# A change to a kernel

A Trainium2 kernel in raw Bass for eight cores. Each change is traced through the code before it is run; then its result is given, and at the end why.

## The inputs

The reference program's inputs, by name, type and shape, before any split over the cores:

~~~text
L0_attn_x: float32 [8, 2048, 1024]
L0_attn_Wq: float32 [1024, 1024]
L0_attn_Wk: float32 [1024, 1024]
L0_attn_Wv: float32 [1024, 1024]
L0_attn_Wo: float32 [1024, 1024]
L0_attn_Wd: float32 [1, 1024]
L0_attn_bd: float32 [1]
L0_attn_out_scale: float32 [1]
L0_ffn_kernel: float32 [1024, 1024]
L0_ffn_bias: float32 [1024]
L0_ffn_a: float32 [1024, 16]
L0_ffn_b: float32 [16, 1024]
L1_attn_W_write: float32 [1024, 1024]
L1_attn_W_read: float32 [1024, 1024]
L1_attn_decay: float32 []
L1_attn_log_alpha: float32 []
L1_ffn_W1: float32 [4096, 1024]
L1_ffn_b1: float32 [4096]
L1_ffn_W2: float32 [1024, 4096]
L1_ffn_b2: float32 [1024]
~~~

## The kernel

This version passes the check below. Parts that the changes do not touch are left out, as marked.

~~~python
import numpy as np
import ml_dtypes
import concourse.bass as bass
import concourse.mybir as mybir
from concourse.bass_utils import run_bass_kernel_spmd
F32 = mybir.dt.float32
BF16 = mybir.dt.bfloat16
FP8 = mybir.dt.float8e4
AF = mybir.ActivationFunctionType
ALU = mybir.AluOpType
AX = mybir.AxisListType
D = 1024
T = 2048
NC8 = 8
NT = 4
TS = 512
NCH = 16
DFF = 4096
NF = 32
CH = 2064
PAD = 16
# ... lines 22 to 24 left out
EPS_BN = 1.0e-5
EPS_LD = 1.0e-8
S_RX, S_CT, S_B1, S_IN = 0, 16, 80, 112
S_N = 128
class Queue:
    def __init__(self, nc, ctx, name):
        cm = nc.semaphore("s_" + name)
        self.sem = cm.__enter__()
        ctx.append(cm)
        self.count = 0
        self.prog = []
    def do(self, fn, *after):
        self.count += 1
        self.prog.append((after, fn, self.sem, 1))
        return (self.sem, self.count)
    def quiet(self, fn, *after):
        self.prog.append((after, fn, None, 0))
    def emit(self, eng):
        seen = {}
        for after, fn, sem, inc in self.prog:
            for tok in after:
                if tok is None:
                    continue
                s, v = tok
# ... lines 49 to 51 left out
            inst = fn(eng)
            if inst is not None and inc:
                inst.then_inc(sem, inc)
class Chan:
    def __init__(self, nc, ctx, name):
        cm = nc.semaphore("d_" + name)
        self.sem = cm.__enter__()
        ctx.append(cm)
        self.count = 0
    def dma(self, q, dst, src, *after, **kw):
        self.count += 16
        q.prog.append((after, lambda e: e.dma_start(dst, src, **kw), self.sem, 16))
        return (self.sem, self.count)
def build_nc():
    nc = bass.Bass("TRN2", target_bir_lowering=False)
    ctx = []
    def din(name, shape, dt=F32):
        return nc.dram_tensor(name, shape, dt, kind="ExternalInput").ap()
    x_in = din("x", [T, D])
    Wq = din("Wq", [D, D])
    Wk = din("Wk", [D, D])
    Wv = din("Wv", [D, D])
    WoT = din("WoT", [D, D])
    Wd = din("Wd", [1, D])
    kern = din("kern", [D, D])
    b0_in = din("b0", [1, D])
    aT_in = din("aT", [16, D])
    bm_in = din("bm", [16, D])
    Ww = din("Ww", [D, D])
    WrT = din("WrT", [D, D])
    W1T = din("W1T", [D, DFF])
    W2T = din("W2T", [DFF, D])
    b2_in = din("b2", [1, D])
    small_in = din("small", [128, S_N])
    tabF = din("tabF", [128, 2048])
    negT = din("negT", [128, 1024], BF16)
    ident_in = din("ident", [128, 128], BF16)
    out = nc.dram_tensor("out", [T, D], F32, kind="ExternalOutput").ap()
    res_d = nc.dram_tensor("res_d", [T, D], F32, kind="Internal").ap()
    bnc = nc.dram_tensor("bnc", [1, 16], F32, kind="Internal").ap()
    def sb(name, shape, dt):
        cm = nc.sbuf_tensor(name, shape, dt)
        h = cm.__enter__()
        ctx.append(cm)
        return h
    def chan(name):
        return Chan(nc, ctx, name)
    XN = sb("XN", [128, NC8 * CH], BF16)
    V = sb("V", [128, NCH * 1024], BF16)
    R = [sb(f"R{k}", [128, 8192], BF16) for k in range(6)]
    P = sb("P", [128, NCH * 512], BF16)
    XR = sb("XR", [128, 4096], F32)
    ident = sb("identS", [128, 128], BF16)
    MS = sb("MS", [128, 512], F32)
    CV = sb("CV", [128, 512], F32)
    b2r = sb("b2r", [128, 1024], F32)
    xnat = sb("xnat", [128, 2048], BF16)
    small = sb("smallS", [128, S_N], F32)
    col = sb("col", [128, 208], F32)
    A8 = sb("A8", [128, 1024], FP8)
# ... lines 112 to 129 stand in the diff
        pb.append(cm.__enter__())
        ctx.append(cm)
    pbB = [b.ap().bitcast(BF16) for b in pb]
    pe = Queue(nc, ctx, "pe")
    dve = Queue(nc, ctx, "dve")
    act = Queue(nc, ctx, "act")
    pool = Queue(nc, ctx, "pool")
    sp = Queue(nc, ctx, "sp")
    ncol = [0]
    def cols(n=1):
        a = ncol[0]
        ncol[0] += n
        assert ncol[0] <= 208
        return col[:, a:a + n]
    c_eps, c_eld, c_mh = cols(), cols(), cols()
    st = [cols(12) for _ in range(2)]
    mv = [cols(2) for _ in range(3)]
    lnv = [cols() for _ in range(3)]
    rs = [cols() for _ in range(3)]
    r1 = [cols() for _ in range(3)]
    nm = [cols() for _ in range(3)]
# ... lines 151 to 157 stand in the diff
    gs, gsr = cols(2), cols(2)
    thr, nthr = cols(2), cols(2)
    eg, gam, lg, alp = cols(), cols(), cols(), cols()
    rx = cols(16)
    osc = small[:, S_IN + 1:S_IN + 2]
    ldb_t = cols(16)
    def ps_ring():
        freed = [None] * 8
        nxt = [0]
        def take():
            b = nxt[0]
            nxt[0] = (b + 1) % 8
            return b
        return freed, take
    freed, take = ps_ring()
    def group(b, pairs, osl=None, before=None, firsts=None):
        n = len(pairs)
        tok = None
        for k, pr in enumerate(pairs):
            lhs, rhs = pr[0], pr[1]
            toks = list(pr[2:])
            if k == 0:
                toks += [freed[b]]
                if before is not None:
                    toks += list(before)
            o = pb[b][:, :] if osl is None else pb[b][:, 0:osl]
            fn = (lambda t, o=o, lhs=lhs, rhs=rhs, f=(k == 0), l=(k == n - 1):
                  t.matmul(o, lhs, rhs, start=f, stop=l))
            if k == n - 1:
                tok = pe.do(fn, *toks)
            else:
                pe.quiet(fn, *toks)
        return tok
    def xn(dc, t0, n):
        a = dc * CH + PAD + t0
        return XN[:, a:a + n]
    def xkey(dc, i):
        a = dc * CH + PAD - 1 + 128 * i
        return XN[:, a:a + 128]
    ch_c = [chan(f"c{k}") for k in range(9)]
    t_small = ch_c[0].dma(act, small[:, :], small_in)
    t_ident = ch_c[1].dma(act, ident[:, :], ident_in)
    dve.quiet(lambda v: v.memset(c_eps, EPS_LN))
    dve.quiet(lambda v: v.memset(c_eld, EPS_LD))
    t_cst = dve.do(lambda v: v.memset(c_mh, -0.5))
    t_z = None
    for dc in range(NC8):
        t_z = dve.do(lambda v, dc=dc: v.memset(XN[:, dc * CH:dc * CH + PAD], 0.0))
    def rows(w, k, n=1):
        if n == 1:
            return bass.AP(w.tensor, k * 128 * D, [[D, 128], [1, D]])
        return bass.AP(w.tensor, k * 128 * D, [[D, 128], [128 * D, n], [1, D]])
    ch_v = [chan(f"wv{k}") for k in range(8)]
    ch_o = [chan(f"wo{k}") for k in range(8)]
    t_v, t_o = [], []
    for k in range(8):
        t_v.append(ch_v[k].dma(pool, R[0][:, k * 1024:(k + 1) * 1024], rows(Wv, k)))
        t_o.append(ch_o[k].dma(pool, R[1][:, k * 1024:(k + 1) * 1024], rows(WoT, k)))
# ... lines 216 to 223 stand in the diff
    seq = [0]
    def ln_stats(buf, *after):
        n = seq[0]
        seq[0] += 1
        a, b = n % 2, n % 3
        ta = dve.do(lambda v: v.bn_stats(st[a][:, 0:6], buf[:, 0:512]), st_free[a], after[0])
        tb = dve.do(lambda v: v.bn_stats(st[a][:, 6:12], buf[:, 512:1024]), after[-1])
        tc = dve.do(lambda v: v.bn_aggr(mv[b], st[a]), ta, tb)
        st_free[a] = tc
        td = act.do(lambda s: s.activation(lnv[b], mv[b][:, 1:2], AF.Ln, bias=c_eps), tc, t_cst)
        te = act.do(lambda s: s.activation(rs[b], lnv[b], AF.Exp, scale=-0.5), td)
        return n, b, tc, te
    def ln_norm(h, buf):
        n, b, tc, te = h
        o = xna[n % 2]
        tok = dve.do(lambda v: v.tensor_scalar(o, buf, mv[b][:, 0:1], rs[b], ALU.subtract, ALU.mult),
                     te, *nat_free[n % 2])
        return tok
    def ln_turn(h, tok):
        n = h[0]
        o = xna[n % 2]
        b = take()
        t = None
        for dc in range(NC8):
            fn = (lambda p, dc=dc: p.transpose(pbB[b][:, dc * 128:(dc + 1) * 128],
                                               o[:, dc * 128:(dc + 1) * 128], ident[:, :]))
            if dc == 0:
                pe.quiet(fn, tok, freed[b], t_ident)
            elif dc < 7:
                pe.quiet(fn)
            else:
                t = pe.do(fn)
        nat_free[n % 2] = (t,)
        return b, t
    XN3 = XN.ap().rearrange("p (a c) -> p a c", a=NC8)
    def ln_land(bt, c, eng):
        b, t = bt
        tok = eng.do(lambda v: (v.copy if eng is act else v.tensor_copy)(
            XN3[:, :, PAD + 128 * c:PAD + 128 * c + 128],
            pbB[b].rearrange("p (a c) -> p a c", a=NC8)), t, t_z)
        freed[b] = tok
        return tok
    Wvo = R[2]
    def ev_act_scale(o, b, scale, tok, *after):
        t = act.do(lambda s: s.activation(o, pb[b][:, :], AF.Copy, scale=scale), tok, *after)
        freed[b] = t
        return t
    def ev_act(o, b, tok, *after, n=512):
        t = act.do(lambda s: s.copy(o, pb[b][:, 0:n]), tok, *after)
        freed[b] = t
        return t
    banks = [take() for _ in range(8)]
    vo_done = [None] * 8
    for k in range(8):
        for dc in range(8):
            fn = (lambda t, k=k, dc=dc: t.matmul(
                pb[banks[dc]][:, :], R[0][:, k * 1024 + dc * 128:k * 1024 + (dc + 1) * 128],
                R[1][:, k * 1024:k * 1024 + 512], start=(k == 0), stop=(k == 7)))
            if k == 7:
                vo_done[dc] = pe.do(fn, t_v[k], t_o[k])
            else:
                pe.quiet(fn, t_v[k], t_o[k])
    wvo_tok = [None] * 16
    for dc in range(8):
        wvo_tok[2 * dc] = ev_act_scale(Wvo[:, dc * 1024:dc * 1024 + 512], banks[dc], osc, vo_done[dc], t_small)
    def vo_second(dc):
        b = take()
        tok = group(b, [(R[0][:, k * 1024 + dc * 128:k * 1024 + (dc + 1) * 128],
                         R[1][:, k * 1024 + 512:k * 1024 + 1024]) for k in range(8)])
        wvo_tok[2 * dc + 1] = ev_act_scale(Wvo[:, dc * 1024 + 512:dc * 1024 + 1024], b, osc, tok)
        return tok
    xn_tok = [None] * NCH
    h0 = [None] * NCH
    nrm = [None] * NCH
    lgt = [None] * NCH
    x_tok = [None] * NCH
    wd_tok = [None]
    def x_load(c):
        gate = t_o[6] if c == 0 else None
        x_tok[c] = ch_x[c % 4].dma(sp, xr[c % 4], bass.AP(x_in.tensor, c * 128 * D, [[D, 128], [1, D]]),
                                   xr_free[c % 4], gate)
    def ln0_a(c):
        h0[c] = ln_stats(xr[c % 4], x_tok[c])
    def ln0_b(c):
        nrm[c] = ln_norm(h0[c], xr[c % 4])
        xr_free[c % 4] = nrm[c]
        o = xna[h0[c][0] % 2]
        lgt[c] = dve.do(lambda v: v.scalar_tensor_tensor(
            wdj, o, 1.0, wdr, ALU.mult, ALU.mult, accum_out=logit[:, c:c + 1]),
            wd_tok[0], nrm[c], lgt[c - 1] if c else None)
        if c + 4 < NCH:
            x_load(c + 4)
    def ln0_c(c):
        bt = ln_turn(h0[c], nrm[c])
        nat_free[h0[c][0] % 2] += (lgt[c],)
        xn_tok[c] = ln_land(bt, c, act)
# ... lines 320 to 333 stand in the diff
        if dc == 1:
            ln0_a(0)
        if dc == 2:
            ln0_a(1)
            ln0_b(0)
        if dc == 3:
            ln0_a(2)
            ln0_b(1)
        if dc == 5:
            ln0_c(0)
        if dc == 6:
            ln0_a(3)
            ln0_b(2)
    ln0_c(1)
    vtok = [[None, None] for _ in range(NCH)]
    def vproj(c, W, wt):
        for hf in range(2):
            b = take()
            prs = []
            for dc in range(NC8):
                prs.append((xn(dc, 128 * c, 128), W[:, dc * 1024 + hf * 512:dc * 1024 + hf * 512 + 512],
                            wt[2 * dc + hf]) + ((xn_tok[c],) if dc == 0 else ()))
            tok = group(b, prs)
            vtok[c][hf] = ev_act(V[:, c * 1024 + hf * 512:c * 1024 + hf * 512 + 512], b, tok)
        return tok
    for c in range(NCH):
        if c + 4 < NCH:
            ln0_a(c + 4)
        if c + 3 < NCH:
            ln0_b(c + 3)
# ... lines 364 to 379 stand in the diff
    t1 = dve.do(lambda v: v.reduce_max(wmx[:, 4:5], wmx[:, 0:4], axis=AX.X), t1)
    t1 = pool.do(lambda g: g.tensor_reduce(wmr[0:1, :], wmx[:, 4:5], axis=AX.C, op=ALU.max), t1)
    ch_bn = chan("bn")
    t1 = ch_bn.dma(pool, bnc[0:1, 0:1], wmr[0:1, :], t1)
    t1 = ch_bn.dma(pool, wmr, bass.AP(bnc.tensor, 0, [[0, 128], [1, 1]]), t1)
    t1 = dve.do(lambda v: v.tensor_scalar_mul(s0, wmr, 1.0 / 7.0), t1)
    t_r0 = dve.do(lambda v: v.reciprocal(r0, s0), t1)
    t_kq = []
# ... lines 388 to 413 stand in the diff
        b = take()
# ... lines 415 to 470 stand in the diff
    def thr_scale():
        t1 = pool.do(lambda g: g.tensor_scalar(gsr, gsr, 1.0 / (DFF * D), EPS_BN, ALU.mult, ALU.add), t_thr[0])
        pool.quiet(lambda g: g.tensor_scalar(thr, gsr, 0.5, None, ALU.mult), t1)
        t_thr[0] = pool.do(lambda g: g.tensor_scalar(nthr, gsr, -0.5, None, ALU.mult))
    mk_free = [None] * 3
    mk_tok = {}
    p_tok = [None] * NCH
    sgrp = [(j, i) for j in range(NT) for i in range(4 * j, NCH)]
    def mask_make(n):
        if n >= len(sgrp):
            return
        j, i = sgrp[n]
        k = i - 4 * j
        m = n % 3
        if k < 4:
            w = 128 * (k + 1)
            u0 = 384 - 128 * k
            t1 = dve.do(lambda v: v.scalar_tensor_tensor(
                mask[m][:, 0:w], DT[:, u0:u0 + w], ld[:, i:i + 1], NG[:, u0:u0 + w], ALU.mult, ALU.add),
                t_ld, t_tab, t_ng, mk_free[m])
            mk_tok[n] = act.do(lambda s: s.activation(mask[m][:, 0:w], mask[m][:, 0:w], AF.Exp), t1)
        else:
# ... lines 493 to 506 stand in the diff
                P[:, i * 512:i * 512 + w], pb[b][:, 0:w], mask[m][:, 0:w], ALU.mult), tok, mk_tok[n])
            mk_free[m] = t3
# ... lines 509 to 535 stand in the diff
    def out0(c):
        bs = [take(), take()]
        m = c % 4
        n_s = NCH - c
        seqs = []
        for hf in range(2):
            for d in range(8):
                seqs.append((hf, xn(d, 128 * c, 128), Wf[:, d * 1024 + hf * 512:d * 1024 + hf * 512 + 512],
                             (wf_tok[2 * d + hf],)))
            for i in range(c, NCH):
                seqs.append((hf, P[:, i * 512 + 128 * m:i * 512 + 128 * m + 128],
                             V[:, i * 1024 + hf * 512:i * 1024 + hf * 512 + 512], (p_tok[i], vtok[i][hf])))
        tot = 8 + n_s
        cnt = [0, 0]
        toks = [None, None]
        for hf, lhs, rhs, af in seqs:
            f, l = cnt[hf] == 0, cnt[hf] == tot - 1
            cnt[hf] += 1
            af = af + ((freed[bs[hf]],) if f else ())
            fn = (lambda t, hf=hf, lhs=lhs, rhs=rhs, f=f, l=l:
                  t.matmul(pb[bs[hf]][:, :], lhs, rhs, start=f, stop=l))
            if l:
                toks[hf] = pe.do(fn, *af)
            else:
                pe.quiet(fn, *af)
        buf = rbuf[c]
        te = []
        for hf in range(2):
            t = dve.do(lambda v, hf=hf: v.tensor_tensor(
                buf[:, hf * 512:hf * 512 + 512], pb[bs[hf]][:, :], buf[:, hf * 512:hf * 512 + 512], ALU.add),
                toks[hf], xb_tok[c])
            freed[bs[hf]] = t
            te.append(t)
        h = ln_stats(buf, te[0], te[1])
        b = h[1]
        ta = dve.do(lambda v: v.tensor_scalar_add(r1[b], rs[b], 1.0), h[3])
# ... lines 572 to 601 stand in the diff
            return
        q_n[0] += 1
        s = order[u]
        if u < 32:
            fb, dc = divmod(u, 8)
            src = bass.AP(W1T.tensor, 128 * dc * DFF + fb * 1024, [[DFF, 128], [1, 1024]])
            dst = w1q(fb, dc, 0, 1024)
            e = 0
        else:
            fc = u - 32
            src = rows(W2T, fc)
            dst = w2q(fc, 0, 1024)
            e = 1
        t = ch_g[s].dma(sp, stage[s], src, stage_free[s])
        a = u % 2
        ta = dve.do(lambda v: v.tensor_scalar(A8s[a], stage[s], nthr[:, e:e + 1], None, ALU.is_lt, saturate=False),
                    t, q_a[a], t_thr[0])
        return (u, s, a, e, dst, ta)
    def quant_land(hq, *after):
        u, s, a, e, dst, ta = hq
        tb = dve.do(lambda v: v.scalar_tensor_tensor(
            dst, stage[s], thr[:, e:e + 1], A8s[a], ALU.is_gt, ALU.subtract, saturate=False), ta, *after)
        q_a[a] = tb
        stage_free[s] = tb
        if u < 32:
            w1_tok[u // 8] = tb
        else:
            w2_tok[u - 32] = tb
    q_open = []
    def quant(n, *after):
        for _ in range(n):
            hq = quant_unit()
            if hq is not None:
                q_open.append(hq)
# ... lines 636 to 740 stand in the diff
        b = take()
        prs = [(w1q(fb, dc, f0, 128), xn(dc, TS * j, TS)) for dc in range(8)]
        prs[0] = prs[0] + (w1_tok[fb],)
        tok = group(b, prs)
        t = act.do(lambda s: s.activation(hid(fc), pb[b][:, :], AF.Relu,
                                          bias=small[:, S_B1 + fc:S_B1 + fc + 1]), tok)
# ... lines 747 to 805 stand in the diff
            pe.emit(t)
        @blk.vector
        def _(v):
            dve.emit(v)
        @blk.scalar
        def _(s):
            act.emit(s)
        @blk.gpsimd
        def _(g):
            pool.emit(g)
        @blk.sync
        def _(s):
            sp.emit(s)
    for cm in reversed(ctx):
        cm.__exit__(None, None, None)
    return nc
def _tables():
# ... lines 823 to 833 left out
    small = np.zeros((128, S_N), dtype=f)
    for m in range(16):
        small[:, S_RX + m] = 128 * (m + 1) - 1 - np.arange(128)
    for j in range(4):
        for i in range(16):
            small[:, S_CT + 16 * j + i] = 128 * i - 512 * j - 1
    return tab, neg.astype(ml_dtypes.bfloat16), small
def kernel(L0_attn_x, L0_attn_Wq, L0_attn_Wk, L0_attn_Wv, L0_attn_Wo,
# ... lines 842 to 849 left out
    tab, neg, small = _tables()
    small[:, S_B1:S_B1 + 32] = np.asarray(L1_ffn_b1, dtype=f).reshape(32, 128).T
    for k, v in enumerate((L0_attn_bd, L0_attn_out_scale, L1_attn_decay, L1_attn_log_alpha)):
        small[:, S_IN + k] = np.asarray(v, dtype=f).reshape(-1)[0]
    shared = {
        "Wq": c(L0_attn_Wq),
        "Wk": c(L0_attn_Wk),
        "Wv": c(L0_attn_Wv),
        "WoT": c(np.asarray(L0_attn_Wo).T),
        "Wd": c(np.asarray(L0_attn_Wd).reshape(1, D)),
        "kern": c(L0_ffn_kernel),
        "b0": c(np.asarray(L0_ffn_bias).reshape(1, D)),
        "aT": c(np.asarray(L0_ffn_a).T),
        "bm": c(L0_ffn_b),
        "Ww": c(L1_attn_W_write),
        "WrT": c(np.asarray(L1_attn_W_read).T),
        "W1T": c(np.asarray(L1_ffn_W1).T),
        "W2T": c(np.asarray(L1_ffn_W2).T),
        "b2": c(np.asarray(L1_ffn_b2).reshape(1, D)),
        "small": small,
        "tabF": tab,
        "negT": neg,
# ... lines 872 to 875 left out
    for ci in range(n):
        m = dict(shared)
        m["x"] = np.ascontiguousarray(x[ci])
        in_maps.append(m)
    nc = build_nc()
    res = run_bass_kernel_spmd(nc, in_maps, core_ids=list(range(n)))
    out = np.stack([np.asarray(r["out"]) for r in res.results], axis=0)
    return out.astype(np.float32)
~~~

## The check

Each version is built for the chip and then run in the instruction-level simulator with its race detector on. The run must end, and the outputs must be finite and agree with the reference within bounds. A version can fail by a data race, a semaphore race, a deadlock, NaN or inf, wrong values, a read of memory that it has not written, or a refusal by the build. The simulator fills memory that was never written with NaN and refuses most reads of bytes that still belong to an earlier tile.

## Change 1, to the kernel above

~~~diff
--- before.py
+++ after.py
@@ -112,18 +112,22 @@
     Rf = [r.ap().bitcast(F32) for r in R]
     R8 = [r.ap().bitcast(FP8) for r in R]
     PF = P.ap().bitcast(F32)
-    mask = [Rf[3][:, 512 * k:512 * k + 512] for k in range(3)]
-    Bc = Rf[3][:, 1536:2048]
-    DT = Rf[3][:, 2048:2560]
-    b0r = Rf[3][:, 2560:3584]
-    NG = R[3][:, 7168:7680]
+    mask = [Rf[0][:, 512 * k:512 * k + 512] for k in range(3)]
+    Bc = Rf[0][:, 1536:2048]
+    DT = Rf[0][:, 2048:2560]
+    b0r = Rf[0][:, 2560:3584]
+    NG = R[0][:, 7168:7680]
     A8b = sb("A8b", [128, 1024], FP8)
     A8s = [A8[:, :], A8b[:, :]]
     wdr = PF[:, 0:1024]
     wdj = P[:, 6144:7168]
-    aTs = P[0:16, 2048:3072]
-    bms = P[0:16, 3072:4096]
-    g_sb = [R[4][:, 0:4096], R[4][:, 4096:8192]]
+    aTs = xnat[0:16, 0:1024]
+    bms = xnat[0:16, 1024:2048]
+    g_sb = R[1][:, 0:4096]
+    slot4 = [Rf[3][:, 1024 * k:1024 * k + 1024] for k in range(4)]
+    slot4 += [Rf[4][:, 1024 * k:1024 * k + 1024] for k in range(4)]
+    rbuf = [slot4[c % 6] for c in range(NCH)]
+    st_slot = [slot4[6], slot4[7], Rf[1][:, 2048:3072], Rf[1][:, 3072:4096]]
     pb = []
     for k in range(8):
         cm = nc.psum_tensor(f"pb{k}", [128, 512], F32)
@@ -151,7 +155,7 @@
     logit = cols(16)
     ldt = cols(16)
     ld = cols(16)
-    wsum = cols(32)
+    wsum = small[:, S_CT:S_CT + 64]
     wmx = cols(5)
     wmr = cols()
     r0, s0 = cols(), cols()
@@ -216,8 +220,7 @@
     xr = [XR[:, 1024 * k:1024 * k + 1024] for k in range(4)]
     xna = [xnat[:, 0:1024], xnat[:, 1024:2048]]
     ch_x = [chan(f"x{k}") for k in range(4)]
-    ch_xp = [chan(f"xp{k}") for k in range(4)]
-    ch_rs = [chan(f"rs{k}") for k in range(4)]
+    ch_ys = [chan(f"ys{k}") for k in range(6)]
     xr_free = [None] * 4
     nat_free = [()] * 2
     st_free = [None] * 2
@@ -320,14 +323,11 @@
     for c in range(4):
         x_load(c)
     wd_tok[0] = ch_c[2].dma(sp, wdr, bass.AP(Wd.tensor, 0, [[0, 128], [1, D]]))
-    ch_q = [chan(f"wq{k}") for k in range(2)]
-    ch_k = [chan(f"wk{k}") for k in range(2)]
-    t_q, t_k = [], []
+    ch_w = [chan(f"w{k}") for k in range(8)]
+    t_ww, t_wr, t_q, t_k = [], [], [], []
     for k in range(2):
-        t_q.append(ch_q[k].dma(pool, R[3][:, k * 4096:(k + 1) * 4096], rows(Wq, 4 * k, 4), x_tok[3]))
-        t_k.append(ch_k[k].dma(pool, R[4][:, k * 4096:(k + 1) * 4096], rows(Wk, 4 * k, 4), x_tok[3]))
-    t_a = ch_c[4].dma(pool, aTs, aT_in)
-    t_b = ch_c[5].dma(pool, bms, bm_in)
+        t_ww.append(ch_w[k].dma(pool, R[3][:, k * 4096:(k + 1) * 4096], rows(Ww, 4 * k, 4), x_tok[3]))
+        t_wr.append(ch_w[2 + k].dma(pool, R[4][:, k * 4096:(k + 1) * 4096], rows(WrT, 4 * k, 4)))
     t_vo2 = None
     for dc in range(8):
         t_vo2 = vo_second(dc)
@@ -364,16 +364,64 @@
         if c + 2 < NCH:
             ln0_c(c + 2)
         t_vp = vproj(c, Wvo, wvo_tok)
+    for k in range(2):
+        t_q.append(ch_w[4 + k].dma(pool, R[0][:, k * 4096:(k + 1) * 4096], rows(Wq, 4 * k, 4), t_vo2))
+        t_k.append(ch_w[6 + k].dma(pool, R[1][:, k * 4096:(k + 1) * 4096], rows(Wk, 4 * k, 4)))
+    t_a = ch_c[4].dma(pool, aTs, aT_in, *nat_free[0])
+    t_b = ch_c[5].dma(pool, bms, bm_in, *nat_free[1])
+    t1 = act.do(lambda s: s.activation(eg, small[:, S_IN + 2:S_IN + 3], AF.Exp, scale=-1.0), t_small)
+    t_al = act.do(lambda s: s.activation(alp, small[:, S_IN + 3:S_IN + 4], AF.Exp))
+    t1 = dve.do(lambda v: v.tensor_scalar_add(gam, eg, 1.0), t1)
+    t1 = dve.do(lambda v: v.reciprocal(gam, gam), t1)
+    t_lg = act.do(lambda s: s.activation(lg, gam, AF.Ln), t1)
+    t_rx = act.do(lambda s: s.activation(rx, small[:, S_RX:S_RX + 16], AF.Exp, scale=lg), t_lg)
     t1 = dve.do(lambda v: v.tensor_scalar(ldt, logit, small[:, S_IN:S_IN + 1], None, ALU.add), lgt[15])
     t1 = act.do(lambda s: s.activation(ldt, ldt, AF.Exp, scale=-1.0), t1)
     t1 = dve.do(lambda v: v.tensor_scalar_add(ldt, ldt, 1.0), t1)
     t1 = dve.do(lambda v: v.reciprocal(ldt, ldt), t1)
     t_ld = act.do(lambda s: s.activation(ld, ldt, AF.Ln, bias=c_eld), t1, t_cst)
-    kqf = [Rf[0][:, 0:2048], Rf[0][:, 2048:4096], Rf[1][:, 0:2048], Rf[1][:, 2048:4096]]
+    t_ldb = [None] * NT
+    ldb_c = [ldb_t, logit, ldt]
+    def ldb(j, i):
+        return ldb_c[j][:, i:i + 1]
+    for j in range(3):
+        t_ldb[j] = dve.do(lambda v, j=j: v.tensor_tensor(
+            ldb_c[j], ld, small[:, S_CT + 16 * j:S_CT + 16 * j + 16], ALU.mult), t_ld, t_small)
+    Wp = XR.ap().bitcast(BF16)
+    wp_tok = [None] * 16
+    for dc in range(8):
+        for hf in range(2):
+            b = take()
+            t_wm = group(b, [(R[3][:, k * 1024 + dc * 128:k * 1024 + (dc + 1) * 128],
+                              R[4][:, k * 1024 + hf * 512:k * 1024 + hf * 512 + 512],
+                              t_ww[k // 4], t_wr[k // 4]) for k in range(8)])
+            wp_tok[2 * dc + hf] = ev_act_scale(
+                Wp[:, dc * 1024 + hf * 512:dc * 1024 + hf * 512 + 512], b, alp, t_wm, t_al, *nrm[12:])
+    G = R[5]
+    g_tok = [None] * 16
+    t_gm = None
+    for dc in range(8):
+        for hf in range(2):
+            b = take()
+            t_gm = group(b, [(R[0][:, k * 1024 + dc * 128:k * 1024 + (dc + 1) * 128],
+                              R[1][:, k * 1024 + hf * 512:k * 1024 + hf * 512 + 512],
+                              t_q[k // 4], t_k[k // 4]) for k in range(8)])
+            g_tok[2 * dc + hf] = ev_act_scale(
+                G[:, dc * 1024 + hf * 512:dc * 1024 + hf * 512 + 512], b, 1.0 / 32.0, t_gm)
+    kqf = [Rf[3][:, 0:2048], Rf[3][:, 2048:4096], Rf[4][:, 0:2048], Rf[4][:, 2048:4096]]
     ch_kn = [chan(f"kn{k}") for k in range(4)]
+    ch_t = [chan(f"t{k}") for k in range(3)]
+    ngm = A8.ap().bitcast(BF16)
+    t_b2 = ch_c[3].dma(sp, b2r[:, :], bass.AP(b2_in.tensor, 0, [[0, 128], [1, D]]))
+    t_m1 = ch_c[6].dma(sp, MS[:, :], tabF[:, 1024:1536])
+    t_c1 = ch_c[7].dma(sp, CV[:, :], tabF[:, 1536:2048])
+    t_n1 = ch_c[8].dma(sp, ngm, negT[:, 512:1024])
     t_kn = []
     for k in range(4):
-        t_kn.append(ch_kn[k].dma(sp, kqf[k], rows(kern, 2 * k, 2), t_vo2))
+        t_kn.append(ch_kn[k].dma(sp, kqf[k], rows(kern, 2 * k, 2), t_wm))
+    t_tab = ch_t[0].dma(sp, Rf[0][:, 1536:2560], tabF[:, 0:1024], t_gm)
+    t_ng = ch_t[1].dma(sp, NG, negT[:, 0:512])
+    t_b0 = ch_t[2].dma(sp, b0r, bass.AP(b0_in.tensor, 0, [[0, 128], [1, D]]))
     for k in range(4):
         t1 = dve.do(lambda v, k=k: v.reduce_max(wmx[:, k:k + 1], kqf[k], axis=AX.X,
                                                 apply_absolute_value=True), t_kn[k])
@@ -388,26 +436,6 @@
     for k in range(4):
         t1 = dve.do(lambda v, k=k: v.tensor_scalar(kqf[k], kqf[k], r0, MAGIC, ALU.mult, ALU.add), t_r0)
         t_kq.append(dve.do(lambda v, k=k: v.tensor_scalar(kqf[k], kqf[k], -MAGIC, s0, ALU.add, ALU.mult), t1))
-    G = R[5]
-    g_tok = [None] * 16
-    t_gm = None
-    for dc in range(8):
-        for hf in range(2):
-            b = take()
-            t_gm = group(b, [(R[3][:, k * 1024 + dc * 128:k * 1024 + (dc + 1) * 128],
-                              R[4][:, k * 1024 + hf * 512:k * 1024 + hf * 512 + 512],
-                              t_q[k // 4], t_k[k // 4]) for k in range(8)])
-            g_tok[2 * dc + hf] = ev_act_scale(
-                G[:, dc * 1024 + hf * 512:dc * 1024 + hf * 512 + 512], b, 1.0 / 32.0, t_gm)
-    ch_t = [chan(f"t{k}") for k in range(3)]
-    t_tab = ch_t[0].dma(sp, Rf[3][:, 1536:2560], tabF[:, 0:1024], t_gm)
-    t_ng = ch_t[1].dma(sp, NG, negT[:, 0:512], t_gm)
-    t_b0 = ch_t[2].dma(sp, b0r, bass.AP(b0_in.tensor, 0, [[0, 128], [1, D]]), t_gm)
-    ngm = A8.ap().bitcast(BF16)
-    t_b2 = ch_c[3].dma(sp, b2r[:, :], bass.AP(b2_in.tensor, 0, [[0, 128], [1, D]]))
-    t_m1 = ch_c[6].dma(sp, MS[:, :], tabF[:, 1024:1536])
-    t_c1 = ch_c[7].dma(sp, CV[:, :], tabF[:, 1536:2048])
-    t_n1 = ch_c[8].dma(sp, ngm, negT[:, 512:1024])
     Wf = R[2]
     wf_tok = [None] * 16
     def lora(dc, hf):
@@ -415,56 +443,51 @@
         tok = pe.do(lambda t: t.matmul(pb[b][:, :], aTs[:, dc * 128:(dc + 1) * 128],
                                        bms[:, hf * 512:hf * 512 + 512], start=True, stop=True),
                     t_a, t_b, freed[b])
+        nat_free[0] = nat_free[1] = (tok,)
         src = kqf[dc // 2][:, (dc % 2) * 1024 + hf * 512:(dc % 2) * 1024 + hf * 512 + 512]
         t = dve.do(lambda v: v.tensor_tensor(Wf[:, dc * 1024 + hf * 512:dc * 1024 + hf * 512 + 512],
                                              pb[b][:, :], src, ALU.add), tok, t_kq[dc // 2], t_vp)
         freed[b] = t
         wf_tok[2 * dc + hf] = t
-    gt = [[None] * 8 for _ in range(2)]
-    def gproj(j, between=None):
-        dst = g_sb[j % 2]
+    gt = [None] * 8
+    def gproj(j):
         for ec in range(8):
             b = take()
             prs = [(G[:, dc * 1024 + ec * 128:dc * 1024 + (ec + 1) * 128], xn(dc, TS * j, TS),
                     g_tok[2 * dc + ec // 4]) for dc in range(8)]
             prs[0] = prs[0] + tuple(xn_tok[4 * j:4 * j + 4])
             tok = group(b, prs)
-            gt[j % 2][ec] = ev_act(dst[:, ec * 512:(ec + 1) * 512], b, tok)
-            if between is not None:
-                between(ec)
-        return tok
-    st_slot = [Rf[0][:, 0:2048], Rf[0][:, 2048:4096], Rf[1][:, 0:2048], Rf[1][:, 2048:4096]]
+            gt[ec] = ev_act(g_sb[:, ec * 512:(ec + 1) * 512], b, tok, t_gm)
+            yield ec, tok
     ch_st = [chan(f"st{k}") for k in range(4)]
     st_used = [None] * 4
     st_n = [0]
-    st_land = [None] * 32
+    st_land = [None] * 64
     def stat_load(u):
         k = u % 4
-        if u < 16:
-            dc, hh = divmod(u, 2)
-            src = bass.AP(W1T.tensor, 128 * dc * DFF + hh * 2048, [[DFF, 128], [1, 2048]])
-            dst = st_slot[k]
+        if u < 32:
+            dc, q = divmod(u, 4)
+            src = bass.AP(W1T.tensor, 128 * dc * DFF + q * 1024, [[DFF, 128], [1, 1024]])
         else:
-            src = rows(W2T, 2 * (u - 16), 2)
-            dst = st_slot[k].rearrange("p (a c) -> p a c", a=2)
+            src = rows(W2T, u - 32)
         fr = st_used[k] if u >= 4 else wf_tok[15]
-        st_land[u] = ch_st[k].dma(sp, dst, src, fr)
+        st_land[u] = ch_st[k].dma(sp, st_slot[k], src, fr)
     def stat_unit(n=1):
         for _ in range(n):
             u = st_n[0]
-            if u >= 32:
+            if u >= 64:
                 return
             st_n[0] += 1
             k = u % 4
             st_used[k] = act.do(lambda s, k=k, u=u: s.activation(
-                st_slot[k], st_slot[k], AF.Abs, accum_out=wsum[:, u:u + 1]), st_land[u])
-            if u + 4 < 32:
+                st_slot[k], st_slot[k], AF.Abs, accum_out=wsum[:, u:u + 1]), st_land[u], t_ldb[2])
+            if u + 4 < 64:
                 stat_load(u + 4)
     t_thr = [None]
     ch_bt = chan("bt")
-    def thr_sums(t):
-        dve.quiet(lambda v: v.reduce_sum(gs[:, 0:1], wsum[:, 0:16], axis=AX.X), t)
-        tb = dve.do(lambda v: v.reduce_sum(gs[:, 1:2], wsum[:, 16:32], axis=AX.X))
+    def thr_sums():
+        dve.quiet(lambda v: v.reduce_sum(gs[:, 0:1], wsum[:, 0:32], axis=AX.X), st_used[3])
+        tb = dve.do(lambda v: v.reduce_sum(gs[:, 1:2], wsum[:, 32:64], axis=AX.X))
         t1 = pool.do(lambda g: g.tensor_reduce(gsr[0:1, :], gs, axis=AX.C, op=ALU.add), tb)
         t1 = ch_bt.dma(sp, bnc[0:1, 2:4], gsr[0:1, :], t1)
         t_thr[0] = ch_bt.dma(sp, gsr, bass.AP(bnc.tensor, 2, [[0, 128], [1, 2]]), t1)
@@ -493,14 +516,13 @@
             mk_tok[n] = act.do(lambda s: s.activation(
                 mask[m], Bc, AF.Exp, bias=ldb(j, i), scale=ld[:, i:i + 1]), t_ldb[j], t_tab, mk_free[m])
     def scores0(j):
-        g = g_sb[j % 2]
         for i in range(4 * j, NCH):
             n = sgrp.index((j, i))
             k = i - 4 * j
             w = 128 * (k + 1) if k < 4 else 512
             m = n % 3
             b = take()
-            tok = group(b, [(xn(ec, 128 * i, 128), g[:, ec * 512:ec * 512 + w], gt[j % 2][ec], xn_tok[i])
+            tok = group(b, [(xn(ec, 128 * i, 128), g_sb[:, ec * 512:ec * 512 + w], gt[ec], xn_tok[i])
                             for ec in range(8)], osl=w)
             mask_make(n + 2)
             t3 = dve.do(lambda v, i=i, b=b, m=m, w=w: v.tensor_tensor(
@@ -509,27 +531,14 @@
             freed[b] = t3
             p_tok[i] = t3
             yield k
-    t_ldb = [None] * NT
-    ldb_c = [ldb_t, logit, ldt]
-    def ldb(j, i):
-        return ldb_c[j][:, i:i + 1]
-    for j in range(3):
-        t_ldb[j] = dve.do(lambda v, j=j: v.tensor_tensor(
-            ldb_c[j], ld, small[:, S_CT + 16 * j:S_CT + 16 * j + 16], ALU.mult), t_ld, t_small)
     xb_tok = [None] * NCH
     xl_tok = [None] * NCH
-    res_tok = [None] * NCH
-    rbuf = [xr[c % 4] for c in range(12)] + [PF[:, 1024 * k:1024 * k + 1024] for k in range(3)] + [xr[0]]
+    y_tok = [None] * NCH
+    b2_tok = [None] * NCH
+    ch_xp = [chan(f"xp{k}") for k in range(6)]
     def resid_load(c):
-        if c < 4:
-            fr = xr_free[c]
-        elif c < 12:
-            fr = res_tok[c - 4]
-        elif c < 15:
-            fr = t_o0[4 * (c - 12) + 3]
-        else:
-            fr = res_tok[8]
-        xl_tok[c] = ch_xp[c % 4].dma(pool, rbuf[c], bass.AP(x_in.tensor, c * 128 * D, [[D, 128], [1, D]]), fr)
+        fr = wf_tok[15] if c < 6 else y_tok[c - 6]
+        xl_tok[c] = ch_xp[c % 6].dma(pool, rbuf[c], bass.AP(x_in.tensor, c * 128 * D, [[D, 128], [1, D]]), fr)
     def resid_bias(c):
         xb_tok[c] = pool.do(lambda g: g.tensor_add(rbuf[c], rbuf[c], b0r), xl_tok[c], t_b0)
     ln1_open = []
@@ -572,30 +581,61 @@
         tb = dve.do(lambda v: v.tensor_scalar(nm[b], mv[b][:, 0:1], rs[b], -1.0, ALU.mult, ALU.mult))
         tn = ln_norm(h, buf)
         tr = act.do(lambda s: s.activation(buf, buf, AF.Identity, bias=nm[b], scale=r1[b]), tn, tb)
-        tp = pool.do(lambda g: g.tensor_add(buf, buf, b2r[:, :]), tr, t_b2)
-        ts = ch_rs[c % 4].dma(pool, bass.AP(res_d.tensor, c * 128 * D, [[D, 128], [1, D]]), buf, tp)
-        res_tok[c] = ts
+        b2_tok[c] = pool.do(lambda g: g.tensor_add(buf, buf, b2r[:, :]), tr, t_b2)
         ln1_open.append((c, h, tn))
         return toks[1]
     def turn1():
         c, h, tn = ln1_open.pop(0)
         bt = ln_turn(h, tn)
         xn_tok[c] = ln_land(bt, c, dve)
-    stage = [PF[:, 1024 * k:1024 * k + 1024] for k in range(3)] + xr
-    ch_g = [chan(f"g{k}") for k in range(7)]
-    stage_free = [None] * 7
-    order = [4, 5, 6, 0, 1, 2, 3] * 10
+    def scores1(j):
+        for i in range(4 * j + 4):
+            k = i - 4 * j
+            off = 128 * k if k > 0 else 0
+            n = TS - off
+            b = take()
+            prs = [(xkey(ec, i), xn(ec, TS * j + off, n)) for ec in range(8)]
+            prs[0] = prs[0] + (xn_tok[i], t_z) + tuple(xn_tok[4 * j:4 * j + 4])
+            tok = group(b, prs, osl=n)
+            a = i * 512
+            if k >= 0:
+                t = dve.do(lambda v, b=b, a=a, off=off, n=n: v.tensor_tensor(
+                    P[:, a + off:a + 512], pb[b][:, 0:n], MS[:, 0:n], ALU.mult), tok, t_ms)
+            else:
+                t = dve.do(lambda v, b=b, a=a, k=k: v.scalar_tensor_tensor(
+                    P[:, a:a + 512], pb[b][:, :], rx[:, -k - 1:-k], CV[:, :], ALU.mult, ALU.mult),
+                    tok, t_rx, t_cv)
+            freed[b] = t
+            p_tok[i] = t
+            yield i
+    def pv1(c):
+        m = c % 4
+        buf = rbuf[c]
+        for hf in range(2):
+            b = take()
+            tok = group(b, [(P[:, i * 512 + 128 * m:i * 512 + 128 * m + 128],
+                             V[:, i * 1024 + hf * 512:i * 1024 + hf * 512 + 512], p_tok[i], vtok[i][hf])
+                            for i in range(c + 1)])
+            t = dve.do(lambda v, hf=hf, b=b: v.tensor_tensor(
+                buf[:, hf * 512:hf * 512 + 512], pb[b][:, :], buf[:, hf * 512:hf * 512 + 512], ALU.add),
+                tok, b2_tok[c])
+            freed[b] = t
+        y_tok[c] = ch_ys[c % 6].dma(pool, bass.AP(res_d.tensor, c * 128 * D, [[D, 128], [1, D]]), buf, t)
+    xrs = [XR[:, 1024 * k:1024 * k + 1024] for k in range(4)]
+    stage = st_slot + xrs
+    ch_g = [chan(f"g{k}") for k in range(8)]
+    stage_free = [None] * 8
+    order = [0, 1, 2, 3] * 8 + [0, 1, 4, 5, 6, 7] * 6
     q_n = [0]
     q_a = [None, None]
     w1_tok = [None] * 4
     w2_tok = [None] * NF
-    vp1_done = [None]
     def w1q(fb, dc, f0, n):
         a = (fb % 2) * 8192 + dc * 1024 + f0
-        return R8[4 + fb // 2][:, a:a + n]
+        return R8[5 if fb < 2 else 2][:, a:a + n]
     def w2q(fc, c0, n):
         a = (fc % 16) * 1024 + c0
-        return R8[2 + fc // 16][:, a:a + n]
+        return R8[fc // 16][:, a:a + n]
     def quant_unit(*after):
         u = q_n[0]
         if u >= 64:
@@ -636,105 +676,85 @@
             while len(q_open) > (1 if hq is not None else 0):
                 quant_land(q_open.pop(0), *after)
     t_o0 = [None] * NCH
-    for c in range(4):
-        resid_load(c)
-    for c in range(4):
-        resid_bias(c)
-    def lora_pair(dc):
-        lora(dc, 0)
-        lora(dc, 1)
     mask_make(0)
     mask_make(1)
-    gproj(0, lora_pair)
-    t1 = act.do(lambda s: s.activation(eg, small[:, S_IN + 2:S_IN + 3], AF.Exp, scale=-1.0), t_small)
-    t_al = act.do(lambda s: s.activation(alp, small[:, S_IN + 3:S_IN + 4], AF.Exp))
-    t1 = dve.do(lambda v: v.tensor_scalar_add(gam, eg, 1.0), t1)
-    t1 = dve.do(lambda v: v.reciprocal(gam, gam), t1)
-    t_lg = act.do(lambda s: s.activation(lg, gam, AF.Ln), t1)
-    t_rx = act.do(lambda s: s.activation(rx, small[:, S_RX:S_RX + 16], AF.Exp, scale=lg), t_lg)
+    for ec, t_g in gproj(0):
+        pass
     t1 = dve.do(lambda v: v.scalar_tensor_tensor(MS[:, :], MS[:, :], lg, ngm, ALU.mult, ALU.add),
                 t_lg, t_m1, t_n1)
     t_ms = act.do(lambda s: s.activation(MS[:, :], MS[:, :], AF.Exp), t1)
     t_cv = act.do(lambda s: s.activation(CV[:, :], CV[:, :], AF.Exp, scale=lg), t_c1)
-    for u in range(4):
-        stat_load(u)
-    ch_ww = [chan(f"ww{k}") for k in range(8)]
-    ch_wr = [chan(f"wr{k}") for k in range(8)]
-    t_ww, t_wr = [], []
     for j in range(NT):
         for k in scores0(j):
-            if (k % 3 == 2) if j < 2 else (k % 2 == 1):
+            if j == 0 and 6 <= k < 14:
+                lora(k - 6, 0)
+                lora(k - 6, 1)
+            if j > 0 and k % 2 == 1:
                 stat_unit()
-            if k == 3 and ln1_open:
-                turn1()
-        if j == 2:
-            stat_unit(32)
-            thr_sums(st_used[3])
-        if j + 1 < NT:
-            gproj(j + 1, lambda ec: stat_unit() if ec == 2 or (j == 1 and ec == 5) else None)
+        if j == 0:
+            for u in range(4):
+                stat_load(u)
+            for c in range(6):
+                resid_load(c)
+            for c in range(4):
+                resid_bias(c)
         for m in range(4):
             c = 4 * j + m
             t_o0[c] = out0(c)
-            if ln1_open and len(ln1_open) > 1:
+            if m > 0:
                 turn1()
-            if 1 <= c < 12:
-                resid_load(c + 3)
-            if c == 11:
-                resid_load(15)
-            if 2 <= c < 12:
-                resid_bias(c + 2)
-            if c == 11:
-                resid_bias(14)
-                resid_bias(15)
-                thr_scale()
-            stat_unit(2)
-            if 8 <= c < 12:
-                for k in (2 * c - 16, 2 * c - 15):
-                    t_ww.append(ch_ww[k].dma(pool, R[0][:, k * 1024:(k + 1) * 1024], rows(Ww, k), *st_used))
-                    t_wr.append(ch_wr[k].dma(pool, R[1][:, k * 1024:(k + 1) * 1024], rows(WrT, k)))
-    for k in range(3):
-        stage_free[k] = res_tok[12 + k]
-        stage_free[4 + k] = res_tok[9 + k]
-    stage_free[3] = res_tok[15]
-    Wp = R[3]
-    wp_tok = [None] * 16
-    for dc in range(8):
-        for hf in range(2):
-            b = take()
-            tok = group(b, [(R[0][:, k * 1024 + dc * 128:k * 1024 + (dc + 1) * 128],
-                             R[1][:, k * 1024 + hf * 512:k * 1024 + hf * 512 + 512],
-                             t_ww[k], t_wr[k]) for k in range(8)])
-            wp_tok[2 * dc + hf] = ev_act_scale(
-                Wp[:, dc * 1024 + hf * 512:dc * 1024 + hf * 512 + 512], b, alp, tok,
-                t_al, p_tok[15], xb_tok[15])
-            if dc == 2 and hf == 0:
+            if m == 0 and j > 0 and j < 3:
+                resid_load(c + 4)
+                resid_load(c + 5)
+            if m == 2 and j < 3:
+                resid_bias(4 * j + 4)
+                resid_bias(4 * j + 5)
+            stat_unit(3)
+            if c == 9:
+                thr_sums()
+        if j + 1 < NT:
+            for ec, t_g in gproj(j + 1):
+                if ec % 2 == 1:
+                    stat_unit()
+            turn1()
+        if j == 2:
+            thr_scale()
+            for k in range(4):
+                stage_free[k] = st_used[k]
+        t_v1 = None
+        for m in range(4):
+            if j == 3 and m == 2:
                 turn1()
-    for c in range(NCH):
-        t_vp1 = vproj(c, Wp, wp_tok)
-    quant(40)
-    def slot(j, i):
-        return i + 12 if j == 0 else i
-    def scores1(j):
-        for i in range(4 * j + 4):
-            k = i - 4 * j
-            off = 128 * k if k > 0 else 0
-            n = TS - off
-            b = take()
-            prs = [(xkey(ec, i), xn(ec, TS * j + off, n)) for ec in range(8)]
-            prs[0] = prs[0] + (xn_tok[i],) + tuple(xn_tok[4 * j:4 * j + 4])
-            tok = group(b, prs, osl=n)
-            a = slot(j, i) * 512
-            if k >= 0:
-                t = dve.do(lambda v, b=b, a=a, off=off, n=n: v.tensor_tensor(
-                    P[:, a + off:a + 512], pb[b][:, 0:n], MS[:, 0:n], ALU.mult), tok, t_ms)
-            else:
-                t = dve.do(lambda v, b=b, a=a, k=k: v.scalar_tensor_tensor(
-                    P[:, a:a + 512], pb[b][:, :], rx[:, -k - 1:-k], CV[:, :], ALU.mult, ALU.mult),
-                    tok, t_rx, t_cv)
-            freed[b] = t
-            p_tok[i] = t
+            t_v1 = vproj(4 * j + m, Wp, wp_tok)
+            stat_unit()
+            if j == 2:
+                quant(1, t_g)
+            if j == 3:
+                quant(2, t_o0[15])
+        for i in scores1(j):
+            if i % 2 == 1:
+                stat_unit()
+                if j == 2:
+                    quant(1, t_g)
+                if j == 3:
+                    for k in range(4):
+                        stage_free[4 + k] = stage_free[4 + k] or t_v1
+                    quant(1, t_o0[15])
+        for m in range(4):
+            c = 4 * j + m
+            pv1(c)
+            stat_unit()
+            if j == 2:
+                quant(2 if m < 2 else 1, t_g)
+            if j == 3:
+                quant(3, t_o0[15])
+            if m in (1, 2) and j < 3:
+                resid_load(c + 5)
+            if m == 3 and j < 3:
+                resid_bias(4 * j + 6)
+                resid_bias(4 * j + 7)
     def hid(fc):
-        return R[fc // 16][:, (fc % 16) * 512:(fc % 16) * 512 + 512]
+        return V[:, fc * 512:fc * 512 + 512]
     h_tok = [None] * NF
     def ffn1(j, fc):
         fb, f0 = fc // 8, (fc % 8) * 128
@@ -747,59 +767,38 @@
         freed[b] = t
         h_tok[fc] = t
     r_tok = [None] * NCH
-    ch_out = [chan(f"out{k}") for k in range(4)]
+    ch_out = [chan(f"out{k}") for k in range(6)]
+    ch_yl = [chan(f"yl{k}") for k in range(6)]
     out_tok = [None] * NCH
     def res_load(c):
-        fr = stage_free[3 + c] if c < 4 else out_tok[c - 4]
-        r_tok[c] = ch_x[c % 4].dma(sp, xr[c % 4], bass.AP(res_d.tensor, c * 128 * D, [[D, 128], [1, D]]),
-                                   fr, res_tok[c])
+        fr = out_tok[c - 6] if c >= 6 else None
+        r_tok[c] = ch_yl[c % 6].dma(sp, rbuf[c], bass.AP(res_d.tensor, c * 128 * D, [[D, 128], [1, D]]),
+                                    fr, y_tok[c], *(y_tok[10:] if c < 6 else ()))
     def out1(c):
-        j, m = divmod(c, 4)
-        bs = [take(), take()]
-        seqs = []
+        m = c % 4
+        buf = rbuf[c]
         for hf in range(2):
-            for i in range(c + 1):
-                a = slot(j, i) * 512 + 128 * m
-                seqs.append((hf, P[:, a:a + 128], V[:, i * 1024 + hf * 512:i * 1024 + hf * 512 + 512],
-                             (p_tok[i], vtok[i][hf])))
-            for fc in range(NF):
-                seqs.append((hf, hid(fc)[:, 128 * m:128 * m + 128], w2q(fc, hf * 512, 512),
-                             (h_tok[fc], w2_tok[fc])))
-        tot = c + 1 + NF
-        cnt = [0, 0]
-        toks = [None, None]
-        for hf, lhs, rhs, af in seqs:
-            f, l = cnt[hf] == 0, cnt[hf] == tot - 1
-            cnt[hf] += 1
-            af = af + ((freed[bs[hf]],) if f else ())
-            fn = (lambda t, hf=hf, lhs=lhs, rhs=rhs, f=f, l=l:
-                  t.matmul(pb[bs[hf]][:, :], lhs, rhs, start=f, stop=l))
-            if l:
-                toks[hf] = pe.do(fn, *af)
-            else:
-                pe.quiet(fn, *af)
-        buf = xr[c % 4]
-        for hf in range(2):
-            t = dve.do(lambda v, hf=hf: v.tensor_tensor(
-                buf[:, hf * 512:hf * 512 + 512], pb[bs[hf]][:, :], buf[:, hf * 512:hf * 512 + 512], ALU.add),
-                toks[hf], r_tok[c])
-            freed[bs[hf]] = t
-        out_tok[c] = ch_out[c % 4].dma(sp, bass.AP(out.tensor, c * 128 * D, [[D, 128], [1, D]]), buf, t)
+            b = take()
+            tok = group(b, [(hid(fc)[:, 128 * m:128 * m + 128], w2q(fc, hf * 512, 512),
+                             h_tok[fc], w2_tok[fc]) for fc in range(NF)])
+            t = dve.do(lambda v, hf=hf, b=b: v.tensor_tensor(
+                buf[:, hf * 512:hf * 512 + 512], pb[b][:, :], buf[:, hf * 512:hf * 512 + 512], ALU.add),
+                tok, r_tok[c])
+            freed[b] = t
+        out_tok[c] = ch_out[c % 6].dma(sp, bass.AP(out.tensor, c * 128 * D, [[D, 128], [1, D]]), buf, t)
     for j in range(NT):
-        scores1(j)
         for fc in range(NF):
             ffn1(j, fc)
             if j == 0 and fc == 0:
-                quant(8)
-                quant(16, t_vp1)
-                quant(1, t_vp1)
-                for c in range(4):
+                quant(21)
+                for c in range(6):
                     res_load(c)
         for m in range(4):
-            out1(4 * j + m)
-            if 4 * j + m + 4 < NCH:
-                res_load(4 * j + m + 4)
-    sp.prog.append((tuple(out_tok[12:]), lambda e: None, None, 0))
+            c = 4 * j + m
+            out1(c)
+            if c + 6 < NCH:
+                res_load(c + 6)
+    sp.prog.append((tuple(out_tok[10:]), lambda e: None, None, 0))
     with nc.Block() as blk:
         @blk.tensor
         def _(t):
~~~

### Trace

1. Hunks in order.
- Aliases: mask, Bc, DT, b0r and NG move from R3 to R0. aTs/bms move to xnat. g_sb becomes one buffer, R1 lower half. New `slot4` covers R3+R4, with six rbufs and four st_slots (R4 upper half, R1 upper half).
- wsum becomes `small[:, 16:80]`. Channels ys, w, xp, yl are new or resized.
- Ww/WrT load first into R3/R4; Wq/Wk load later into R0/R1. Decay constants, ldb, Wp (in XR) and G move forward. kern goes to R3/R4.
- gproj becomes a generator. There are 64 stat units of 1024 columns. rbuf is a ring of six.
- scores1 and the new pv1 run per j inside the main loop. stage/order, w1q, w2q and hid move. The final phase is FFN only.

2. Deadlock. Each token is a value fixed by an instruction already appended, and each queue runs in append order, so no cycle can arise. The danger is instead a token still None when captured, so each list is checked for that below.

3. R3/R4. Ww/WrT are read by the Wp groups, ending at `t_wm`. kern loads wait `t_wm`. kqf is read by lora on VectorE up to `wf_tok[15]`; `resid_load(c<6)` and `stat_load(u<4)` wait for it. The lora calls run at k=6..13 of scores0(0), dc 0..7, so wf_tok[15] exists when the j==0 block reads it. Closed.

4. R0/R1. Wq waits `t_vo2`; Wk is issued behind it on the same queue, and both old weights were last read at t_vo2. Table loads wait `t_gm`; NG and b0r sit behind that wait on sp. mask_make waits t_tab. Byte ranges in R0: masks 0..6143, Bc/DT 6144..10239, b0r 10240..14335, NG 14336..15359. Disjoint. g_sb is bytes 0..8191 of R1, st_slot[2,3] are 8192..16383. R1's upper half is loaded after wf_tok[15], which follows a PE instruction later than t_gm; matmuls complete in program order per the Trainium skill's TensorE page.

5. Does one g_sb allow gproj(j+1) to overwrite a score operand? Each evacuation waits its own group's token, which is later on PE than all of scores0(j). Ordered.

6. xnat. `t_a`/`t_b` wait nat_free[0]/[1], which after ln0_c(14), ln0_c(15) hold the transpose and logit tokens. lora sets both to its own token, so the first out0 ln_norm waits for the last lora.

7. `small` as wsum: columns 16..79; b1 begins at 80. ldb reads columns 16..63 for j=0..2, and stat_unit waits t_ldb[2]. j=3 masks all have k<4, so no ldb(3). Writing logit and ldt as ldb columns comes after t_ld. Disjoint and ordered.

8. Are 64 statistics finished by c==9? j=0: out0 12, gproj 4, vproj 4, scores1 2, pv1 4 = 26. j=1: scores0 6, out0 12, gproj 4, vproj 4, scores1 4, pv1 4 = 60. j=2 scores0: four odd k = 64. thr_sums therefore sees st_used[3] of unit 63. W1 gets 8×4 units, W2 32; the sums split at column 32. Complete.

9. rbuf ring. Loads 0..5 at j=0; pv1(1),(2) load 6,7 with y_tok[0],[1]; out0(4) loads 8,9 with y_tok[2],[3]; pv1(5),(6) load 10,11 (y4,y5); out0(8) loads 12,13 (y6,y7); pv1(9),(10) load 14,15 (y8,y9). All are set. Biases: 0..3, then 4,5 at m==2, 6,7 at m==3, and so on; each precedes its out0. A channel's next DMA follows a wait on the previous one, so no count is shared in flight.

10. xna ring and turn1. out0(4j) leaves one open; m=1..3 turn c-1; the last turns after gproj(j+1), and for j=3 before vproj(14). out0(4j+2) finds 4j turned. scores0(j) and gproj(j+1) read old chunks not yet turned. scores1(j) reads chunks up to 4j+3, all new; xkey(0) reads the zero pad column.

11. V and P per j. vproj(c, Wp) for c ≤ 4j+3 overwrites V chunks that later out0 calls (i ≥ c') do not read. scores1(j) writes P[0..4j+3] after out0(4j+3); scores0(j+1) writes P[4j+4..]. pv1(c) reads columns from 128m, and off = 128k ≤ 128m for i ≤ c. rx index -k-1 runs 0..11. Writers wait PE tokens later than the old reads.

12. Wp in XR: evacuations wait `nrm[12:]`, the last reads of the four x buffers, and t_al. It is last read at vproj(15). Stages 4..7 take t_v1 in scores1(3), before use.

13. Does quant overrun into live memory? j=2: 4 + 6 + (2+2+1+1) = 16 units, exactly fb 0,1 into R5, gated by t_g, the last gproj(3) token. j=3: 8 + 8 = 16 more, units 16..31 into R2, gated by t_o0[15]. pv1(3): 12, reaching 44. `quant(21)` does 20 and its last trip lands the open one. Unit 32 starts after scores1(3). w2 fc 0..15 in R0 overwrites b0r and masks: VectorE already waited xb_tok[15] and every mk_tok. fc 24..31 overwrites stages 2,3, but `order` uses only 0,1,4..7 from unit 32. Stages 0,1 are the upper half of R4, clear of the rbufs. Closed.

14. hid in V: 32×512 = 16384 columns, the full V. The Relu waits an ffn1 token later on PE than pv1(15), or than the previous out1. w1_tok[0] exists at fc==0; all w2_tok exist before out1.

15. Residual through res_d: pv1 adds PV to the rbuf contents after b2_tok, then stores. `res_load(c<6)` waits `y_tok[10:]`, one per slot, plus y_tok[c]; later ones wait out_tok[c-6]. out1 adds the FFN. The sum is the old one, regrouped in fp32.

16. Resources: named channels sum to 82, plus 5 queue semaphores, below the 256 on the core, of which some are reserved. Added lambdas bind their loop values by default arguments or function locals. Casting loads stay on gpsimd.

17. No fault was found. The riskiest access is the fp8 w1 write into R5 and R2 while attention still runs; `quant(..., t_g)` with exactly 16 units, then t_o0[15], closes it. The forecast is a pass, with residual risk in left-out lines.

Verdict before the run: it passes the check (chance of passing: 88 in 100).

### Result

The version passed the check. It also gave the right result on a Trainium2 chip.

## Why change 1 passed

A near version failed with a data race:

~~~text
RaceCondition: Single-core race (core 0)
WRITE(P) without proper synchronization with prior op READ(P) which is PE instruction #890, but this WRITE is only synchronized with PE instructions through #872.
Prior Instruction I-1062 :  PE Matmult out=[dt.float32@pb0_set:[[512, 128], [1, 512]]] in=[dt.bfloat16@P_set+3584:[[8192, 16], [1, 512]], dt.bfloat16@P_set+2048:[[8192, 16], [1, 128]]] start_tensor_calc=True stop_tensor_calc=True tile_size=(32, 128) tile_position=(0, 0)  update:S[s_pe]++1
[cut]
~~~

From that version to this one:

~~~diff
--- before.py
+++ after.py
@@ -122,6 +122,6 @@
     wdr = PF[:, 0:1024]
     wdj = P[:, 6144:7168]
-    aTs = P[0:16, 2048:3072]
-    bms = P[0:16, 3072:4096]
+    aTs = xnat[0:16, 0:1024]
+    bms = xnat[0:16, 1024:2048]
     g_sb = R[1][:, 0:4096]
     slot4 = [Rf[3][:, 1024 * k:1024 * k + 1024] for k in range(4)]
@@ -368,6 +368,6 @@
         t_q.append(ch_w[4 + k].dma(pool, R[0][:, k * 4096:(k + 1) * 4096], rows(Wq, 4 * k, 4), t_vo2))
         t_k.append(ch_w[6 + k].dma(pool, R[1][:, k * 4096:(k + 1) * 4096], rows(Wk, 4 * k, 4)))
-    t_a = ch_c[4].dma(pool, aTs, aT_in)
-    t_b = ch_c[5].dma(pool, bms, bm_in)
+    t_a = ch_c[4].dma(pool, aTs, aT_in, *nat_free[0])
+    t_b = ch_c[5].dma(pool, bms, bm_in, *nat_free[1])
     t1 = act.do(lambda s: s.activation(eg, small[:, S_IN + 2:S_IN + 3], AF.Exp, scale=-1.0), t_small)
     t_al = act.do(lambda s: s.activation(alp, small[:, S_IN + 3:S_IN + 4], AF.Exp))
@@ -444,4 +444,5 @@
                                        bms[:, hf * 512:hf * 512 + 512], start=True, stop=True),
                     t_a, t_b, freed[b])
+        nat_free[0] = nat_free[1] = (tok,)
         src = kqf[dc // 2][:, (dc % 2) * 1024 + hf * 512:(dc % 2) * 1024 + hf * 512 + 512]
         t = dve.do(lambda v: v.tensor_tensor(Wf[:, dc * 1024 + hf * 512:dc * 1024 + hf * 512 + 512],
~~~

In this order `lora` runs inside `scores0(0)`, at k = 6 to 13, so its operands must outlive score writes that fill P from chunk 0 upward. The near version kept `aTs = P[0:16, 2048:3072]` and `bms = P[0:16, 3072:4096]`, which are chunks 4 to 7 of P. The message's matmul reads P+2048 and P+3584, which fits `lora(0, 1)`. With eight matmuls per score group, the unsynchronised write is likely chunk 4's: #872 would end its group, and #890 is 18 PE instructions later. Its wait covers only its own group's token. Even in program order, chunks 4, 5 and 6 are overwritten before the first `lora`.

The passing version uses xnat, which no score writes. The loads wait `*nat_free[0]` and `*nat_free[1]`, the last transposes and logit reads. `nat_free[0] = nat_free[1] = (tok,)` makes the first `ln_norm` of `out0` wait for the last `lora`. The deciding rule, from the message, is that a write must be synchronised with every earlier read of the same bytes by another engine.

The original kernel also held these operands in P, but `gproj(0, lora_pair)` finished every `lora` on PE before the first score group, whose token the P write waits for. A version with xnat but without the new waits was not run.

The trace in hindsight. The forecast was right. Step 6 decided it: it follows xnat from the last transposes through the loads and the last `lora` to the first `ln_norm`. It does not say why P had become unusable, and step 17 ranks the fp8 weight writes as riskier; no run shown tests those waits by removal. Recounted: 26, 60 and 64 statistics units; 16, 16 and 12 quant units, then 20; 82 named channels. The pass agrees with the ring, stage and residual orders of steps 8 to 15. The chip's correct result is separate evidence that this version works there. Step 17 left some risk to unprinted lines, but no finding rested on them.

To carry over. When a small matmul is moved into a loop that fills a large buffer, check that its operands do not alias chunks the loop writes before or during its reads; if they move to another shared buffer, check both the wait before their load and the wait on their last read before that buffer is reused.
